# A change to a kernel

A Trainium2 kernel in Tile for eight cores. Each change is traced through the code before it is run; then its result is given, and at the end why.

## The inputs

From the reference program:

~~~python
kernel_name = 'mk_macaron_d2_jaxref_r8_be6ae6'
~~~

The reference program's inputs, by name, type and shape, before any split over the cores:

~~~text
L0_attn_x: bfloat16 [16, 512, 128]
L0_attn_WQ: bfloat16 [128, 128]
L0_attn_WK: bfloat16 [128, 128]
L0_attn_WV: bfloat16 [128, 128]
L0_ffn_Wg: bfloat16 [128, 8]
L0_ffn_bg: bfloat16 [8]
L0_ffn_W1: bfloat16 [8, 128, 512]
L0_ffn_b1: bfloat16 [8, 512]
L0_ffn_W2: bfloat16 [8, 512, 128]
L0_ffn_b2: bfloat16 [8, 128]
L1_attn_W_in: bfloat16 [512, 128]
L1_attn_conv_w1: bfloat16 [256, 4]
L1_attn_conv_b1: bfloat16 [256]
L1_attn_conv_w2: bfloat16 [256, 4]
L1_attn_conv_b2: bfloat16 [256]
L1_attn_conv_gates: bfloat16 [2]
L1_attn_W_x: bfloat16 [96, 256]
L1_attn_W_dt: bfloat16 [256, 64]
L1_attn_b_dt: bfloat16 [256]
L1_attn_A_log: bfloat16 [256, 16]
L1_attn_D_param: bfloat16 [256]
L1_attn_W_out: bfloat16 [128, 256]
L1_ffn_gate_w: bfloat16 [128, 8]
L1_ffn_w1: bfloat16 [8, 128, 512]
L1_ffn_b1: bfloat16 [8, 512]
L1_ffn_w2: bfloat16 [8, 512, 128]
L1_ffn_b2: bfloat16 [8, 128]
L1_ffn_gamma: bfloat16 [128]
L1_ffn_beta: bfloat16 [128]
~~~

## The kernel

This version passes the check below. Parts that the changes do not touch are left out, as marked.

~~~python
import concourse.bass as bass
import concourse.tile as tile
from concourse import mybir
from concourse.masks import make_identity
A = mybir.AluOpType
F = mybir.ActivationFunctionType
AX = mybir.AxisListType
BF = mybir.dt.bfloat16
FH = mybir.dt.float16
F32 = mybir.dt.float32
I32 = mybir.dt.int32
U32 = mybir.dt.uint32
CAP = 2458.0
EPS = 1e-5
NEG = -1.0e30
ALL = [list(range(8))]
def input_shard_spec():
    return {"L0_attn_x": (("core_a", "core_b", "hbm"), None, None)}
def kernel(tc, ins, outs):
    from contextlib import ExitStack
    nc = tc.nc
    V, S, G, PE, SP = nc.vector, nc.scalar, nc.gpsimd, nc.tensor, nc.sync
    out = outs[0]
    es = ExitStack()
    with es:
        cst = es.enter_context(tc.sbuf_pool(name="cst", bufs=1))
        wk = es.enter_context(tc.sbuf_pool(name="wk", bufs=2))
        w1p = es.enter_context(tc.sbuf_pool(name="w1p", bufs=1))
# ... lines 29 to 37 left out
        mp = es.enter_context(tc.psum_pool(name="mp", bufs=2))
        dram = es.enter_context(tc.tile_pool(name="dr", bufs=1, space=bass.MemoryType.DRAM))
        pid = V.partition_id()
        xin = ins["L0_attn_x"]
        xb = [w1p.tile([128, 4, 128], BF, name=f"xk0{h}") for h in range(2)]
        for h in range(2):
            SP.dma_start(out=xb[h][:], in_=xin[h, :, :].rearrange("(p j) d -> p j d", j=4))
        def load(name, shape, ap, dt=BF):
            t = cst.tile(shape, dt, name=name)
            SP.dma_start(out=t[:], in_=ap)
            return t
# ... lines 49 to 54 left out
        def load_moe(i, pre, w1, b1, w2, b2):
            W1[i] = cst.tile([128, 8, 512], BF, name=f"W1_{i}")
            W2[i] = cst.tile([128, 8, 4, 128], BF, name=f"W2_{i}")
            b1b[i] = load(f"b1b{i}", [128, 8, 4], ins[b1][:, :].rearrange("e (p c) -> p e c", c=4))
            b2r[i] = cst.tile([32, 4, 128], BF, name=f"b2r{i}")
            G.memset(b2r[i][:], 0.0)
            for q in range(4):
                SP.dma_start(out=W1[i][:, 2 * q : 2 * q + 2, :], in_=ins[w1][2 * q : 2 * q + 2, :, :].rearrange("e d f -> d e f"))
                SP.dma_start(out=W2[i][:, 2 * q : 2 * q + 2, :, :], in_=ins[w2][2 * q : 2 * q + 2, :, :].rearrange("e (p c) d -> p e c d", c=4))
            for j in range(4):
                SP.dma_start(out=b2r[i][8 * j : 8 * j + 8, j, :], in_=ins[b2][:, :])
        load_moe(0, "L0", "L0_ffn_W1", "L0_ffn_b1", "L0_ffn_W2", "L0_ffn_b2")
        WQ = load("WQ", [128, 128], ins["L0_attn_WQ"][:, :])
        WK = load("WK", [128, 128], ins["L0_attn_WK"][:, :])
        WV = load("WV", [128, 128], ins["L0_attn_WV"][:, :])
# ... lines 70 to 83 left out
        idf = cst.tile([128, 128], F32, name="idf")
        make_identity(nc, idf[:])
        idb = cst.tile([128, 128], BF, name="idb")
        idh = cst.tile([128, 128], FH, name="idh")
        G.tensor_copy(out=idb[:], in_=idf[:])
        G.tensor_copy(out=idh[:], in_=idf[:])
        onesb = cst.tile([128, 128], BF, name="onesb")
        G.memset(onesb[:], 1.0)
        U = cst.tile([128, 128], BF, name="U")
        G.affine_select(out=U[:], in_=onesb[:], pattern=[[1, 128]], compare_op=A.is_gt, fill=0.0, base=0, channel_multiplier=-1)
        cmask = cst.tile([128, 128], BF, name="cmask")
        G.memset(cmask[:], 0.0)
        G.affine_select(out=cmask[:], in_=cmask[:], pattern=[[-1, 128]], compare_op=A.is_ge, fill=NEG, base=0, channel_multiplier=1)
        iota8 = cst.tile([128, 8], F32, name="iota8")
        G.iota(iota8[:], pattern=[[1, 8]], base=0, channel_multiplier=0, allow_small_or_imprecise_dtypes=True)
        rtab = cst.tile([128, 16], F32, name="rtab")
        G.memset(rtab[:, 0:8], 1.0)
        G.memset(rtab[:, 8:16], 0.0)
        rlt = cst.tile([128, 8], F32, name="rlt")
        V.tensor_copy(out=rlt[:], in_=rtab[:, bass.ds(8 - pid, 8)])
        def tof(src, shape, name):
            t = cst.tile(shape, F32, name=name)
            G.tensor_copy(out=t[:], in_=src[:])
            return t
# ... lines 108 to 112 left out
        x = [cst.tile([128, 4, 128], F32, name=f"x{h}") for h in range(2)]
        for h in range(2):
            G.tensor_copy(out=x[h][:], in_=xb[h][:])
        def rsqrt(v, n):
            y = wk.tile([128, n], F32, name="rs_y")
            t = wk.tile([128, n], F32, name="rs_t")
            V.tensor_scalar(out=y[:].bitcast(I32), in0=v[:].bitcast(I32), scalar1=1, scalar2=None, op0=A.arith_shift_right)
            V.tensor_scalar(out=y[:].bitcast(I32), in0=y[:].bitcast(I32), scalar1=-1.0, scalar2=float(0x5F3759DF), op0=A.mult, op1=A.add)
            for _ in range(2):
                V.scalar_tensor_tensor(out=t[:], in0=y[:], scalar=-0.5, in1=y[:], op0=A.mult, op1=A.mult)
                V.tensor_tensor(out=t[:], in0=t[:], in1=v[:], op=A.mult)
                V.scalar_tensor_tensor(out=y[:], in0=t[:], scalar=1.5, in1=y[:], op0=A.add, op1=A.mult)
            return y
        epsq = cst.tile([128, 2], F32, name="epsq")
        G.memset(epsq[:, 0:1], EPS)
        G.memset(epsq[:, 1:2], EPS * EPS)
        def ln(h, dt, double=False, act=False, src=None, nact=False):
            src = x[h] if src is None else src
            st = wk.tile([128, 4, 6], F32, name="ln_st")
            mv = wk.tile([128, 4, 2], F32, name="ln_mv")
            for j in range(4):
                V.bn_stats(out=st[:, j, :], in_=src[:, j, :])
            for j in range(4):
                V.bn_aggr(out=mv[:, j, :], in_=st[:, j, :])
            yield
            n = 8 if double else 4
            if act:
                r = wk.tile([128, n], F32, name="ln_ra")
                lv = wk.tile([128, n], F32, name="ln_lv")
                if double:
                    S.activation(lv[:, 0:4], mv[:, :, 1], F.Ln, scale=1.0 + EPS, bias=epsq[:, 1:2])
                S.activation(lv[:, n - 4 : n], mv[:, :, 1], F.Ln, bias=epsq[:, 0:1])
                S.activation(r[:], lv[:], F.Exp, scale=-0.5)
            else:
                ve = wk.tile([128, n], F32, name=f"ln_ve{n}")
                if double:
                    V.tensor_scalar(out=ve[:, 0:4], in0=mv[:, :, 1], scalar1=1.0 + EPS, scalar2=EPS * EPS, op0=A.mult, op1=A.add)
                V.tensor_scalar(out=ve[:, n - 4 : n], in0=mv[:, :, 1], scalar1=EPS, scalar2=None, op0=A.add)
                r = rsqrt(ve, n)
            yield
            xn = f2p.tile([128, 4, 128], F32, name="f2k") if dt == F32 else wk.tile([128, 4, 128], dt, name="xnh")
            if nact:
                nb = wk.tile([128, 4], F32, name="ln_nb")
                V.scalar_tensor_tensor(out=nb[:], in0=mv[:, :, 0], scalar=-1.0, in1=r[:, 0:4], op0=A.mult, op1=A.mult)
            for j in range(4):
                if nact:
                    S.activation(xn[:, j, :], src[:, j, :], F.Identity, scale=r[:, j : j + 1], bias=nb[:, j : j + 1])
                else:
                    V.tensor_scalar(out=xn[:, j, :], in0=src[:, j, :], scalar1=mv[:, j, 0:1], scalar2=r[:, j : j + 1], op0=A.subtract, op1=A.mult)
            if double:
                ca = wk.tile([128, 4], F32, name="ln_ca")
                cbv = wk.tile([128, 4], F32, name="ln_cb")
                V.tensor_scalar(out=ca[:], in0=r[:, 4:8], scalar1=0.5, scalar2=1.0, op0=A.mult, op1=A.add)
                V.scalar_tensor_tensor(out=cbv[:], in0=r[:, 4:8], scalar=-0.5, in1=mv[:, :, 0], op0=A.mult, op1=A.mult)
                self_res = (ca, cbv)
            else:
                self_res = None
            yield
            return xn, self_res
        def residual(h, res, eng):
            ca, cbv = res
            for j in range(4):
                eng.tensor_scalar(out=x[h][:, j, :], in0=x[h][:, j, :], scalar1=ca[:, j : j + 1], scalar2=cbv[:, j : j + 1], op0=A.mult, op1=A.add)
        def route(h, xf, i):
            ps = mp.tile([128, 4, 8], F32, name="mps")
            for j in range(4):
                PE.matmul(ps[:, j, :], lhsT=xf[:, j * 128 : (j + 1) * 128], rhs=Wg[i][:], start=True, stop=True)
            yield
            lg = wk.tile([128, 4, 8], F32, name="lg")
            if i == 0:
# ... lines 183 to 185 left out
            mx = wk.tile([128, 4, 8], F32, name="mx")
            mi = wk.tile([128, 4, 8], U32, name="mi")
            for j in range(4):
                V.max(out=mx[:, j, :], in_=lg[:, j, :])
                V.max_index(out=mi[:, j, :], in_max=mx[:, j, :], in_values=lg[:, j, :])
            yield
            idx = wk.tile([128, 4, 2], F32, name="idx")
            V.tensor_copy(out=idx[:], in_=mi[:, :, 0:2])
            oh = wk.tile([128, 4, 2, 8], BF, name=f"oh{h}")
            for k in range(2):
                V.tensor_tensor(out=oh[:, :, k, :], in0=iota8[:].unsqueeze(1).to_broadcast([128, 4, 8]), in1=idx[:, :, k : k + 1].to_broadcast([128, 4, 8]), op=A.is_equal)
            df = wk.tile([128, 4], F32, name=f"df{h}")
            V.tensor_tensor(out=df[:], in0=mx[:, :, 0], in1=mx[:, :, 1], op=A.subtract)
            yield
            return oh, df
        def halfgates(th):
            g = wk.tile([128, 4, 2], F32, name="g")
            V.tensor_scalar(out=g[:, :, 0], in0=th[:], scalar1=0.25, scalar2=0.25, op0=A.mult, op1=A.add)
            V.tensor_scalar(out=g[:, :, 1], in0=th[:], scalar1=-0.25, scalar2=0.25, op0=A.mult, op1=A.add)
            return g
        def gates(oh, g, h):
            w = wk.tile([128, 4, 8], F32, name=f"w{h}")
            t = wk.tile([128, 4, 8], F32, name="wt")
            V.tensor_tensor(out=w[:], in0=oh[:, :, 0, :], in1=g[:, :, 0:1].to_broadcast([128, 4, 8]), op=A.mult)
            V.tensor_tensor(out=t[:], in0=oh[:, :, 1, :], in1=g[:, :, 1:2].to_broadcast([128, 4, 8]), op=A.mult)
            V.tensor_tensor(out=w[:], in0=w[:], in1=t[:], op=A.add)
            return w
        def gatesT(w, h):
            ps = mp.tile([32, 128], F32, name="mps")
            PE.transpose(ps[:], w[:].rearrange("p j e -> p (j e)"), idf[:])
            wT = wk.tile([32, 128], FH, name=f"wT{h}")
            V.tensor_copy(out=wT[:], in_=ps[:])
            return wT
        def capacity(ohs):
            cps = mp.tile([128, 16], F32, name="mps")
# ... lines 221 to 225 left out
            mine = wk.tile([128, 16], F32, name="cmine")
            V.tensor_copy(out=mine[:], in_=cps[:])
            every = wk.tile([128, 8, 16], F32, name="cevery")
# ... lines 229 to 233 left out
            for h in range(2):
                pps = mp.tile([128, 4, 16], F32, name="mps")
# ... lines 236 to 245 left out
                ph = wk.tile([128, 4, 16], F32, name=f"pos{h}")
                V.tensor_copy(out=ph[:], in_=pps[:])
                pos.append(ph)
            em = wk.tile([128, 8, 16], F32, name="em")
            V.tensor_tensor(out=em[:], in0=every[:], in1=rlt[:].unsqueeze(2).to_broadcast([128, 8, 16]), op=A.mult)
            base = wk.tile([128, 16], F32, name="base")
            V.reduce_sum(out=base[:], in_=em[:].rearrange("p r k -> p k r"), axis=AX.X)
            tot = wk.tile([128, 8], F32, name="tot")
            V.reduce_sum(out=tot[:], in_=every[:, :, 0:8].rearrange("p r k -> p k r"), axis=AX.X)
            V.tensor_tensor(out=base[:, 8:16], in0=base[:, 8:16], in1=tot[:], op=A.add)
            thr = wk.tile([128, 16], F32, name="thr")
            V.tensor_scalar(out=thr[:], in0=base[:], scalar1=-1.0, scalar2=CAP, op0=A.mult, op1=A.add)
            res = []
            for h in range(2):
                kp = wk.tile([128, 4, 16], F32, name="kp")
                V.tensor_tensor(out=kp[:], in0=pos[h][:], in1=thr[:].unsqueeze(1).to_broadcast([128, 4, 16]), op=A.is_lt)
                o2 = wk.tile([128, 4, 2, 8], F32, name=f"ohk{h}")
# ... lines 263 to 265 left out
        class Moe:
# ... lines 267 to 279 left out
            def prep(self, act=False, lnact=False, src=None, nact=False):
                h, i = self.h, self.i
                self.xT = wk.tile([128, 512], FH, name=f"xT{h}")
                xn, res = yield from ln(h, F32, double=(i == 1), act=lnact, src=src, nact=nact)
                ps = mp.tile([128, 512], F32, name="mps")
                for j in range(4):
                    PE.transpose(ps[:, j * 128 : (j + 1) * 128], xn[:, j, :], idf[:])
                yield
                self.xf = xf = f2p.tile([128, 512], F32, name="f2k")
                if act:
                    if i == 1:
                        S.activation(self.xT[:], ps[:], F.Identity, scale=gaf[:, 0:1], bias=bef[:, 0:1])
                    else:
                        S.copy(self.xT[:], ps[:])
                if nact:
                    S.activation(xf[:], ps[:], F.Identity, scale=gaf[:, 0:1], bias=bef[:, 0:1])
                elif i == 1:
                    V.tensor_scalar(out=xf[:], in0=ps[:], scalar1=gaf[:, 0:1], scalar2=bef[:, 0:1], op0=A.mult, op1=A.add)
                else:
                    V.tensor_copy(out=xf[:], in_=ps[:])
                if not act:
                    V.tensor_copy(out=self.xT[:], in_=xf[:])
                if res is not None:
                    residual(h, res, V if not act else G)
                yield
            def route(self):
                self.oh, self.df = yield from route(self.h, self.xf, self.i)
            def th(self):
                self.t = wk.tile([128, 4], F32, name="th")
                S.activation(self.t[:], self.df[:], F.Tanh, scale=0.5)
            def gate(self, oh=None):
                self.w = gates(self.oh if oh is None else oh, halfgates(self.t), self.h)
            def mm1(self, e, c0, c1):
                i = self.i
                if c0 == 0:
                    if self.wide == 2:
                        t = w1p.tile([128, 4, 512], FH, name=f"{'BC'[e // 4]}b{e % 4}")
                        self.hT[e] = [t[:, 0:2, :], t[:, 2:4, :]]
                    elif self.wide == 1 and e >= 6:
                        self.hT[e] = [dap.tile([128, 2, 512], FH, name="dA")[:] for _ in range(2)]
                    else:
                        t = htp.tile([128, 4, 512], FH, name="hT")
                        self.hT[e] = [t[:, 0:2, :], t[:, 2:4, :]]
                hT = self.hT[e]
                for c in range(c0, c1):
                    ps = mm.tile([128, 512], F32, name="mm1")
                    PE.matmul(ps[:], lhsT=W1[i][:, e, c::4], rhs=self.xT[:], start=True, stop=True)
                    S.activation(hT[c // 2][:, c % 2, :], ps[:], F.Gelu if i == 1 else F.Gelu_apprx_tanh, bias=b1[i][:, e, c : c + 1])
            def mm2(self, e, j0, j1):
                i, h = self.i, self.h
                hT = self.hT[e]
                if j0 == 0:
                    if (e in self.alt or (self.stash and e in (2, 3, 6))) if (self.stash or self.alt) else (self.w is None and len(self.ypend) >= 2):
                        self.y = ap_.tile([128, 4, 128], F32, name="acc")
                    else:
                        self.y = yp.tile([128, 4, 128], F32, name="y")
# ... lines 336 to 338 left out
                        PE.matmul(y[:, j, :], lhsT=hT[c // 2][:, c % 2, j * 128 : (j + 1) * 128], rhs=W2[i][:, e, c, :], start=(c == 0), stop=(c == 3))
                if j1 == 4:
                    del self.hT[e]
                    self.ypend.append((e, y))
            def evac(self):
                n = self.nst
                if n == 0:
                    self.st = htp.tile([128, 4, 4, 128], FH, name="hT")
                st = self.st[:, n, :, :] if n < 4 else f2p.tile([128, 4, 128], FH, name="f2k")[:]
                S.copy(st, self.ypend[n][1][:])
                self.ypend[n] = (n, st)
                self.nst += 1
            def gate_y(self, n=99):
                while self.ypend and self.w is not None and n > 0:
                    n -= 1
                    e, y = self.ypend.pop(0)
                    if self.last8 and e == 3:
                        self.wT = gatesT(self.w, self.h)
                    if self.last8 and e == 4:
                        self.acc = ap_.tile([128, 4, 128], F32, name="acc")
                        PE.matmul(self.acc[:], lhsT=self.wT[:], rhs=b2r[self.i][:], start=True, stop=True)
                    if self.last8 and e >= 5:
                        if e == 5:
                            self.open_rest()
                        for j in range(4):
                            self.add_direct(e, y, j)
                        continue
                    yg = ygp.tile([128, 4, 128], FH, name="yg")
                    if self.stash and e < 5:
                        for j in range(4):
                            V.tensor_scalar(out=yg[:, j, :], in0=y[:, j, :], scalar1=self.w[:, j, e : e + 1], scalar2=None, op0=A.mult)
                    else:
                        V.tensor_tensor(out=yg[:], in0=y[:], in1=self.w[:, :, e : e + 1].to_broadcast([128, 4, 128]), op=A.mult)
                    self.pend.append((e, yg))
                    if e == (5 if self.pool else 2):
                        self.wT = gatesT(self.w, self.h)
                    if self.ypend and n > 0:
                        self.flush()
            def flush(self):
                while self.pend:
                    e, yg = self.pend.pop(0)
                    first = 6 if self.pool else 0
                    if e < first:
                        self.last = G.tensor_tensor(out=x[self.h][:], in0=x[self.h][:], in1=yg[:], op=A.add)
                        continue
                    if e == first:
                        self.acc = ap_.tile([128, 4, 128], F32, name="acc")
                    PE.matmul(self.acc[:], lhsT=idh[:], rhs=yg[:], start=(e == first), stop=(e == 7), skip_group_check=True)
                    if e == 6:
                        PE.matmul(self.acc[:], lhsT=self.wT[:], rhs=b2r[self.i][:], start=False, stop=False, skip_group_check=True)
            def open_rest(self):
                self.flush()
                self.rest = f2p.tile([128, 4, 128], F32, name="f2k")
                V.tensor_tensor(out=self.rest[:], in0=x[self.h][:], in1=self.acc[:], op=A.add)
            def add_direct(self, e, y, j):
                o = self.rest[:, j, :] if e < 7 else self.out[j // 2][:, (j % 2) * 128 : (j % 2) * 128 + 128]
                V.scalar_tensor_tensor(out=o, in0=y[:, j, :], scalar=self.w[:, j, e : e + 1], in1=self.rest[:, j, :], op0=A.mult, op1=A.add)
            def finish(self):
                self.gate_y()
                self.flush()
                if self.out is None:
                    V.tensor_tensor(out=x[self.h][:], in0=x[self.h][:], in1=self.acc[:], op=A.add)
                else:
                    for u in range(2):
                        V.tensor_tensor(out=self.out[u][:].rearrange("p (j d) -> p j d", j=2), in0=x[self.h][:, 2 * u : 2 * u + 2, :], in1=self.acc[:, 2 * u : 2 * u + 2, :], op=A.add)
        fifo = []
        cur = [None]
        def half1(m):
            if m.done1 == 16:
                return
            e, k = m.done1 // 2, m.done1 % 2
            m.mm1(e, 2 * k, 2 * k + 2)
            m.done1 += 1
            fifo.append((m, e, k))
        def pick(m, pri, early, only=False):
            cand = fifo if cur[0] is None else [t for t in fifo if t[0] is cur[0]]
            if cur[0] is None and pri is not None:
                cand = [t for t in fifo if t[0] is pri] + [t for t in fifo if t[0] is not pri and not only]
            seen = set()
            for t in cand:
                q, e, k = t
                if id(q) in seen:
                    continue
                seen.add(id(q))
                if (q.w is None and not early) or (q.w is None and k == 0 and len(q.ypend) >= q.maxy) or q.done1 < 2 * e + 2 or (q is m and q.done1 == 2 * e + 2):
                    if pri is None:
                        return None
                    continue
                fifo.remove(t)
                cur[0] = q if k == 0 else None
                return t
            return None
        def tick(m=None, side=None, n=1, fast=False, lagj=0, pri=None, early=False, only=False):
            first, second = [], []
            if m is not None and m.done1 < 16:
                e, k = m.done1 // 2, m.done1 % 2
                first = [(e, 2 * k), (e, 2 * k + 1)]
                m.done1 += 1
            n_ = len([t for t in fifo if pri is None or t[0] is pri])
            for _ in range(2 if (n_ > (3 if fast else 4) or m is None) else 1):
                t = pick(m, pri, early, only)
                if t is None:
                    break
                second += [(t[0], t[1], 2 * t[2]), (t[0], t[1], 2 * t[2] + 1)]
            if first:
                fifo.append((m, first[0][0], first[0][1] // 2))
            per = (len(second) + 1) // 2 if first else len(second)
            for u in range(2):
                if first:
                    m.mm1(first[u][0], first[u][1], first[u][1] + 1)
                for q, e, j in second[u * per : (u + 1) * per]:
                    q.mm2(e, j, j + 1)
                    if j == lagj:
                        q.gate_y()
                    if j == max(lagj + 1, 3 if m is not None else 1):
                        q.flush()
                    if j == 3 and e == 7 and q.w is not None:
                        q.finish()
            if side is not None:
                for _ in range(n):
                    next(side, None)
        def settle(q):
            while cur[0] is q:
                _, e, k = pick(None, None, False)
                q.mm2(e, 2 * k, 2 * k + 2)
            q.gate_y()
            q.flush()
        def drain(m, side=None, n=1):
            while any(q is m for q, _, _ in fifo):
                tick(None, side, n)
        C, vaug, pT = {}, [], []
        def setup_attn():
            mps_ = mp.tile([128, 128], F32, name="mps")
            PE.matmul(mps_[:], lhsT=WQ[:], rhs=WK[:], start=True, stop=True)
            Mqk = C['Mqk'] = cst.tile([128, 128], FH, name="Mqk")
            V.tensor_copy(out=Mqk[:], in_=mps_[:])
            wtp = mp.tile([128, 128], BF, name="mps")
            PE.transpose(wtp[:], WV[:], idb[:])
            WVT = C['WVT'] = cst.tile([128, 128], BF, name="WVT")
            V.tensor_copy(out=WVT[:], in_=wtp[:])
            vaug[:] = [cst.tile([128, 4, 130], FH, name="vaug")] * 2
            pT[:] = [cst.tile([128, 4, 512], FH, name="pT")] * 2
            G.memset(vaug[0][:], 1.0)
            G.memset(pT[0][:], 0.0)
        def xT_nat(h, name, act=False):
            xn, _ = yield from ln(h, FH, nact=act)
            ps = mp.tile([128, 512], FH, name="mps")
            for j in range(4):
                PE.transpose(ps[:, j * 128 : (j + 1) * 128], xn[:, j, :], idh[:])
            yield
            xT = wk.tile([128, 512], FH, name=name)
            o, i = xT[:].rearrange("d (p j) -> d j p", j=4), ps[:].rearrange("d (j p) -> d j p", j=4)
            if act:
                S.copy(o, i)
            else:
                V.tensor_copy(out=o, in_=i)
            return xT
        def attn_a(h, st):
            xT = yield from xT_nat(h, "xTn")
            qps = mp.tile([128, 512], F32, name="mps")
            PE.matmul(qps[:], lhsT=C["Mqk"][:], rhs=xT[:], start=True, stop=True)
            qT = hp.tile([128, 512], FH, name="hs")
            V.tensor_scalar(out=qT[:], in0=qps[:], scalar1=float(128.0**-0.5), scalar2=None, op0=A.mult)
            yield
            nm = wk.tile([128, 4], F32, name="snm")
            m4 = wk.tile([128, 4], F32, name="sm")
            st["ss"], st["nm"] = [], nm
            for i in range(4):
                n = (i + 1) * 128
                sp_ = mp.tile([128, 512], F32, name="mps")
                PE.matmul(sp_[:, 0:n], lhsT=qT[:, i * 128 : n], rhs=xT[:, 0:n], start=True, stop=False, skip_group_check=True)
                PE.matmul(sp_[:, i * 128 : n], lhsT=idb[:], rhs=cmask[:], start=False, stop=True, skip_group_check=True)
                z = hp.tile([128, 512], BF, name="db")
                V.tensor_scalar(out=z[:, 0:n], in0=sp_[:, 0:n], scalar1=0.0, scalar2=NEG, op0=A.is_equal, op1=A.mult)
                s = f2p.tile([128, 512], F32, name="f2k")
                V.tensor_tensor_reduce(out=s[:, 0:n], in0=sp_[:, 0:n], in1=z[:, 0:n], scale=1.0, scalar=-3.0e38, op0=A.add, op1=A.max, accum_out=m4[:, i : i + 1])
                G.tensor_scalar(out=nm[:, i : i + 1], in0=m4[:, i : i + 1], scalar1=-1.0, scalar2=None, op0=A.mult)
                st["ss"].append(s)
                yield
            vps = mp.tile([128, 4, 128], F32, name="mps")
            for tb in range(4):
                PE.matmul(vps[:, tb, :], lhsT=xT[:, tb * 128 : (tb + 1) * 128], rhs=C["WVT"][:], start=True, stop=True)
            V.tensor_copy(out=vaug[h][:, :, 0:128], in_=vps[:])
            yield
        def attn_b(h, st):
            ps = []
            for i in range(4):
                n = (i + 1) * 128
                p = dap.tile([128, 512], FH, name="dA")
                S.activation(p[:, 0:n], st["ss"][i][:, 0:n], F.Exp, bias=st["nm"][:, i : i + 1])
                ps.append(p)
            yield
            for i in range(4):
                n = (i + 1) * 128
                p = ps[i]
                tp = mp.tile([128, 4, 128], FH, name="mps")
                for tb in range(i + 1):
                    PE.transpose(tp[:, tb, :], p[:, tb * 128 : (tb + 1) * 128], idh[:])
                V.tensor_copy(out=pT[h][:, 0 : i + 1, i * 128 : n], in_=tp[:, 0 : i + 1, :])
                yield
            for jj in range(2):
                ops = mp.tile([128, 2, 130], F32, name="mps")
                for j2 in range(2):
                    j = jj * 2 + j2
                    for tb in range(4):
                        PE.matmul(ops[:, j2, 0:129], lhsT=pT[h][:, tb, j::4], rhs=vaug[h][:, tb, 0:129], start=(tb == 0), stop=(tb == 3))
                ri = wk.tile([128, 2], F32, name="ri")
                V.reciprocal(out=ri[:], in_=ops[:, :, 128])
                for j2 in range(2):
                    j = jj * 2 + j2
                    V.scalar_tensor_tensor(out=x[h][:, j, :], in0=ops[:, j2, 0:128], scalar=ri[:, j2 : j2 + 1], in1=x[h][:, j, :], op0=A.mult, op1=A.add)
                yield
        def setup_mamba():
            r = {}
            cwf = [tof(cw[k], [128, 2, 4], f"cwf{k}") for k in range(2)]
            r["cbf"] = [tof(cb[k], [128, 2], f"cbf{k}") for k in range(2)]
            r["bdtf"] = tof(bdt, [128, 2], "bdtf")
            Dpf = tof(Dp, [128, 2], "Dpf")
            dg = cst.tile([128, 2, 2, 4, 128], BF, name="dg")
            for k in range(2):
                for c in range(2):
                    for j in range(4):
                        G.tensor_scalar(out=dg[:, k, c, j, :], in0=idb[:], scalar1=cwf[k][:, c, j : j + 1], scalar2=None, op0=A.mult)
            dD = cst.tile([128, 2, 128], BF, name="dD")
            for c in range(2):
                G.tensor_scalar(out=dD[:, c, :], in0=idb[:], scalar1=Dpf[:, c : c + 1], scalar2=None, op0=A.mult)
            r["dg"], r["dD"] = dg, dD
            WinT = cst.tile([128, 4, 128], BF, name="WinT")
            tp = mp.tile([128, 4, 128], BF, name="mps")
            for c in range(4):
                PE.transpose(tp[:, c, :], Win[:, c, :], idb[:])
            V.tensor_copy(out=WinT[:], in_=tp[:])
            WxT = cst.tile([128, 2, 96], BF, name="WxT")
            tp = mp.tile([128, 2, 96], BF, name="mps")
            for c in range(2):
                PE.transpose(tp[:, c, :], Wx[:, c * 128 : (c + 1) * 128], idb[0:96, 0:96])
            V.tensor_copy(out=WxT[:], in_=tp[:])
            WdtT = cst.tile([64, 2, 128], BF, name="WdtT")
            tp = mp.tile([64, 2, 128], BF, name="mps")
            for c in range(2):
                PE.transpose(tp[:, c, :], Wdt[:, c, :], idb[:])
            V.tensor_copy(out=WdtT[:], in_=tp[:])
            WoT = cst.tile([128, 2, 128], BF, name="WoT")
            tp = mp.tile([128, 2, 128], BF, name="mps")
            for c in range(2):
                PE.transpose(tp[:, c, :], Wout[:, c * 128 : (c + 1) * 128], idb[:])
            V.tensor_copy(out=WoT[:], in_=tp[:])
            r.update(WinT=WinT, WxT=WxT, WdtT=WdtT, WoT=WoT)
            An = cst.tile([128, 2, 16], F32, name="An")
            S.activation(An[:], Alg[:], F.Exp)
            G.tensor_scalar(out=An[:], in0=An[:], scalar1=-1.0, scalar2=None, op0=A.mult)
            r["An"] = An
            gm = cst.tile([128, 2], F32, name="gm")
            gmx = cst.tile([128, 1], F32, name="gmx")
            V.reduce_max(out=gmx[:], in_=cgt[:], axis=AX.X)
            V.tensor_scalar(out=gm[:], in0=cgt[:], scalar1=gmx[:, 0:1], scalar2=None, op0=A.subtract)
            S.activation(gm[:], gm[:], F.Exp)
            gs = cst.tile([128, 1], F32, name="gs")
            V.reduce_sum(out=gs[:], in_=gm[:], axis=AX.X)
            V.reciprocal(out=gs[:], in_=gs[:])
            V.tensor_scalar(out=gm[:], in0=gm[:], scalar1=gs[:, 0:1], scalar2=None, op0=A.mult)
            r["gm"] = gm
            Wxg = cst.tile([128, 2, 2, 96], FH, name="Wxg")
            for k in range(2):
                G.tensor_scalar(out=Wxg[:, k, :, :], in0=WxT[:], scalar1=gm[:, k : k + 1], scalar2=None, op0=A.mult)
            r["Wxg"] = Wxg
            dgm = cst.tile([128, 2, 128], FH, name="dgm")
            for k in range(2):
                G.tensor_scalar(out=dgm[:, k, :], in0=idf[:], scalar1=gm[:, k : k + 1], scalar2=None, op0=A.mult)
            r["dgm"] = dgm
            r["xpad"] = [[cst.tile([128, 518], FH, name=f"xpad{h}{c}") for c in range(2)] for h in range(2)]
            for h in range(2):
                for c in range(2):
                    G.memset(r["xpad"][h][c][:, 0:6], 0.0)
            return r
        bcd = [dram.tile([32, 512], FH, name=f"bcd{h}") for h in range(2)]
        def evac(act, o, i):
            if act:
                S.copy(o, i)
            else:
                V.tensor_copy(out=o, in_=i)
        def mamba_1(h, r, m, act=False):
            m["xT"] = yield from xT_nat(h, "xTn", act)
            yield
            for c in range(2):
                ps = mp.tile([128, 512], F32, name="mps")
                PE.matmul(ps[:], lhsT=r["WinT"][:, c, :], rhs=m["xT"][:], start=True, stop=True)
                evac(act or c == 0, r["xpad"][h][c][:, 6:518], ps[:])
            yield
        def mamba_2(h, r, m, act=False):
            m["xc"], m["zs"], m["xk"] = [], [], []
            for c in range(2):
                xk = []
                for k in range(2):
                    ps = mp.tile([128, 512], F32, name="mps")
# ... lines 634 to 636 left out
                    t = w1p.tile([128, 512], FH, name=f"xk{k}{c}")
                    S.activation(t[:], ps[:], F.Silu, bias=r["cbf"][k][:, c : c + 1])
                    xk.append(t)
                    if k == 0:
                        yield
                m["xk"].append(xk)
                yield
            def zproj(c):
                ps = mp.tile([128, 512], F32, name="mps")
                PE.matmul(ps[:], lhsT=r["WinT"][:, 2 + c, :], rhs=m["xT"][:], start=True, stop=True)
                z = wk.tile([128, 512], FH, name=f"zs{c}")
                S.activation(z[:], ps[:], F.Silu)
                m["zs"].append(z)
            zproj(0)
            ps = mp.tile([96, 512], F32, name="mps")
            for q in range(4):
                PE.matmul(ps[:], lhsT=r["Wxg"][:, q % 2, q // 2, :], rhs=m["xk"][q // 2][q % 2][:], start=(q == 0), stop=(q == 3))
            bc = w1p.tile([96, 512], FH, name="bc")
            dtl = f2p.tile([64, 512], FH, name="f2k")
            evac(act, dtl[:], ps[0:64, :])
            S.copy(bc[64:96, :], ps[64:96, :])
            SP.dma_start(out=bcd[h][:], in_=bc[64:96, :])
            m["dtl"] = dtl[:]
            zproj(1)
            m["Bb"] = [w1p.tile([128, 4, 512], FH, name=f"Bb{q}") for q in range(4)]
            m["Cb"] = [w1p.tile([128, 4, 512], FH, name=f"Cb{q}") for q in range(4)]
# ... lines 663 to 665 left out
        def mamba_3(h, r, m, pe=False):
            for c in range(2):
                xk = m["xk"][c]
                xcc = wk.tile([128, 512], FH, name=f"xc{c}")
                if pe:
                    ps = mp.tile([128, 512], F32, name="mps")
                    for k in range(2):
                        PE.matmul(ps[:], lhsT=r["dgm"][:, k, :], rhs=xk[k][:], start=(k == 0), stop=(k == 1))
                    S.copy(xcc[:], ps[:])
                    m["xc"].append(xcc)
                    continue
                V.tensor_scalar(out=xcc[:], in0=xk[0][:], scalar1=r["gm"][:, 0:1], scalar2=None, op0=A.mult)
                V.scalar_tensor_tensor(out=xcc[:], in0=xk[1][:], scalar=r["gm"][:, 1:2], in1=xcc[:], op0=A.mult, op1=A.add)
                m["xc"].append(xcc)
                yield
        def mamba_4(h, r, m):
            m["dls"], m["dxs"], m["yz"] = [], [], []
            for c in range(2):
                ps = mp.tile([128, 512], F32, name="mps")
                PE.matmul(ps[:], lhsT=r["WdtT"][:, c, :], rhs=m["dtl"], start=True, stop=True)
                dl = w1p.tile([128, 512], F32, name=f"dl{c}")
                S.activation(dl[:], ps[:], F.Softplus, bias=r["bdtf"][:, c : c + 1])
                m["dls"].append(dl)
        def mamba_5(m, quick=False):
            for c in range(2):
                dx = wk.tile([128, 512], BF, name=f"dx{c}")
                (V if quick and c == 0 else G).tensor_tensor(out=dx[:], in0=m["dls"][c][:], in1=m["xc"][c][:], op=A.mult)
                m["dxs"].append(dx)
        def scan_a(r, m, q):
            c, n = q // 8, (q % 8) * 2
            dA = dap.tile([128, 2, 512], BF, name="dA")
            for q2 in range(2):
                S.activation(dA[:, q2, :], m["dls"][c][:], F.Exp, scale=r["An"][:, c, n + q2 : n + q2 + 1])
            m.setdefault("dA", {})[q] = dA
        late, accq = [], []
        def scan_late():
            while late:
                late.pop(0)()
        def acc_flush(keep=0):
            while len(accq) > keep:
                accq.pop(0)()
        def scan_b(r, m, q, direct=False, keep=2):
            c, n = q // 8, (q % 8) * 2
            dA = m["dA"].pop(q)
            db = hp.tile([128, 2, 512], BF, name="db")
            if direct:
                for q2 in range(2):
                    ps = mm.tile([128, 512], F32, name="mm1")
# ... lines 714 to 718 left out
            hs = hp.tile([128, 2, 512], BF, name="hs")
# ... lines 720 to 723 left out
            def cmul():
                hc = hcp.tile([128, 2, 512], BF, name="hc")
                (G if q % 2 == 1 and not (q > 13 if m["last"] else q > 11) else V).tensor_tensor(out=hc[:], in0=hs[:], in1=m["Cb"][n // 4][:, n % 4 : n % 4 + 2, :], op=A.mult)
                def acc():
                    if n == 0:
                        m[f"yps{c}"] = ap_.tile([128, 512], F32, name="acc")
                        PE.matmul(m[f"yps{c}"][:], lhsT=r["dD"][:, c, :], rhs=m["xc"][c][:], start=True, stop=False)
                    for q2 in range(2):
                        PE.matmul(m[f"yps{c}"][:], lhsT=idb[:], rhs=hc[:, q2, :], start=False, stop=(n + q2 == 15))
                accq.append(acc)
            late.append(cmul)
            acc_flush(keep)
        def scan_end(m, c, keep=0):
            acc_flush(keep)
            t = w1p.tile([128, 512], BF, name=f"yz{c}")
            V.tensor_tensor(out=t[:], in0=m[f"yps{c}"][:], in1=m["zs"][c][:], op=A.mult)
            m["yz"].append(t)
        def mamba_b(h, r, m):
            ops = mp.tile([128, 4, 128], F32, name="mps")
            for j in range(4):
                for c in range(2):
                    PE.matmul(ops[:, j, :], lhsT=m["yz"][c][:, j::4], rhs=r["WoT"][:, c, :], start=(c == 0), stop=(c == 1))
            V.tensor_tensor(out=x[h][:], in0=ops[:], in1=x[h][:], op=A.add)
        def send(m, last):
            h = m.h
            ev = []
            for u in range(2):
                if last:
                    ev.append(w1p.tile([128, 8, 256], BF, name=f"Bb{u}"))
                else:
                    ev.append(htp.tile([128, 8, 256], BF, name="hT"))
# ... lines 755 to 764 left out
        def run(*gens):
            gens = list(gens)
            while gens:
                for g in list(gens):
                    if next(g, gens) is gens:
                        gens.remove(g)
        def chain(*gens):
            for g in gens:
                yield from g
        def attention(h, st):
            yield from attn_a(h, st)
        warm = cst.tile([128, 1], F32, name="warm")
        V.memset(warm[:], 0.0)
        ACT, PEE, DVE = mybir.EngineType.Activation, mybir.EngineType.PE, mybir.EngineType.DVE
# ... lines 779 to 784 left out
        for m in (D0, D1):
            m.out = [wk.tile([128, 256], BF, name=f"omine{u}") for u in range(2)]
        with tc.manual_schedule(engines={ACT}):
            with tc.manual_schedule(engines={PEE}):
                S.activation(warm[:], warm[:], F.Gelu_apprx_tanh)
                run(A0.prep(act=True, src=xb[0]), A1.prep(act=True, src=xb[1]))
                p = chain(A0.route(), A1.route())
                for _ in range(3):
# ... lines 793 to 810 left out
            if True:
# ... lines 812 to 816 left out
                run(p)
                p = chain(attn_b(0, st), B0.prep(act=True))
                next(p)
                while A1.done1 < 16:
                    tick(A1, p, 2, fast=True)
                run(p)
                drain(A1)
                st1 = {}
                p = chain(attn_a(1, st1), B0.route())
                for _ in range(11):
                    tick(B0, p, 1)
                run(p)
                with tc.issue_after(A1.last.ins if hasattr(A1.last, 'ins') else A1.last):
                    r = setup_mamba()
                p = attn_b(1, st1)
                next(p)
                while B0.done1 < 16:
                    tick(B0, p, 2)
                run(p)
            with tc.manual_schedule(engines={PEE}):
                p = chain(B1.prep(act=True), B1.route())
                next(p), next(p), next(p)
                for _ in range(4):
                    tick(None, early=True, pri=B0)
                B0.evac()
                next(p)
                B0.evac()
                next(p)
                tick(None, early=True, pri=B0)
                half1(B1)
                B0.evac()
                next(p)
                half1(B1)
                B0.evac()
                run(p)
                B0.th()
                B1.th()
                B0.evac()
                tick(None, early=True, pri=B0)
                ohk = capacity([B0.oh, B1.oh])
                half1(B1)
                tick(None, early=True, pri=B0)
                half1(B1)
                tick(None, early=True, pri=B0)
                B0.gate(ohk[0])
                B1.gate(ohk[1])
                for k in range(8):
                    B0.gate_y(1)
                    if k % 2 == 0:
                        half1(B1)
                    B0.flush()
                half1(B1)
                B0.finish()
                p = chain(C0.prep(act=True), C0.route())
                next(p)
                for k in range(4):
                    if k != 2:
                        half1(B1)
                    t = pick(None, None, False)
                    B1.mm2(t[1], 2 * t[2], 2 * t[2] + 2)
                    next(p)
                B1.gate_y()
                B1.flush()
                for _ in range(2):
                    tick(C0, p, 1, fast=True, pri=C0)
                run(p)
                C0.th()
                C0.gate()
                settle(B1)
                while C0.done1 < 16:
                    tick(C0, fast=True, pri=C0, only=True)
                while any(q is C0 for q, _, _ in fifo):
                    tick(None, pri=C0)
                m0, m1 = {"last": False}, {"last": True}
                with tc.manual_schedule(engines={DVE}):
                    p = mamba_1(0, r, m0)
                    next(p), next(p), next(p)
                    def mm2h(n=1):
                        for _ in range(n):
                            t = pick(None, None, False)
                            B1.mm2(t[1], 2 * t[2], 2 * t[2] + 2)
                    B1.alt = (5,)
                    half1(B1)
                    mm2h(2)
                    half1(B1)
                    mm2h(1)
                    half1(B1)
                    mm2h(1)
                    next(p)
                    B1.gate_y(1)
                    half1(B1)
                    mm2h(2)
                    next(p)
                    run(p)
                    B1.gate_y()
                    B1.flush()
                    run(mamba_2(0, r, m0))
                    mm2h(2)
                    mamba_4(0, r, m0)
                    mm2h(2)
                    run(mamba_3(0, r, m0))
                    B1.gate_y(1)
                    B1.flush()
                    mamba_5(m0, True)
                    B1.gate_y(1)
                    B1.flush()
                    q = chain(C1.prep(act=True, nact=True), C1.route())
                    ne = [0]
                    def exps(upto):
                        while ne[0] <= min(upto, 31):
                            scan_a(r, (m0, m1)[ne[0] // 16], ne[0] % 16)
                            ne[0] += 1
                    def step(g, **kw):
                        scan_b(r, (m0, m1)[g // 16], g % 16, **kw)
                        if g in (9, 17, 25):
                            acc_flush(1)
                        if g in (10, 18, 26):
                            scan_end((m0, m0, m1)[g // 8 - 1], (g // 8 - 1) % 2, 3)
                    exps(0)
                    step(0, direct=True)
                    exps(4)
                    B1.finish()
                    next(q), next(q), next(q)
                    step(1)
                    exps(5)
                    next(q), next(q)
                    exps(7)
                    step(2)
                    run(q)
                    C1.maxy = 2
                    tick(C1)
                    C1.th()
                    tick(C1, early=True)
                    step(3, keep=3)
                    tick(C1, early=True)
                    C1.gate()
                    tick(C1, lagj=2)
                    step(4, keep=3)
                    for g in range(5, 8):
                        for _ in range(4):
                            if C1.done1 < 16:
                                tick(C1, lagj=2)
                        step(g, keep=3)
                    exps(13)
                    g = 8
                    while any(q is C1 for q, _, _ in fifo):
                        tick(None, lagj=2)
                        if any(q is C1 for q, _, _ in fifo):
                            step(g)
                            g += 1
                    exps(15)
                    print("g", g)
                    p = mamba_1(1, r, m1, True)
                    next(p), next(p), next(p)
                    S.activation(warm[:], warm[:], F.Silu)
                    step(g)
                    g += 1
                    run(p)
                    while g < 10:
                        step(g)
                        g += 1
                    q = mamba_2(1, r, m1, True)
                    for _ in range(2):
                        next(q), next(q)
                        step(g, keep=3)
                        g += 1
                    run(q)
                    step(g, keep=3)
                    g += 1
                    mamba_4(1, r, m1)
                    acc_flush(2)
                    run(mamba_3(1, r, m1, True))
                    while g < 15:
                        step(g)
                        g += 1
                    mamba_5(m1, True)
                    while g < 16:
                        exps(g + 7)
                        step(g)
                        g += 1
                    exps(g + 7)
                    step(16)
                    step(17)
                    exps(25)
                    step(18)
                    exps(26)
                    mamba_b(0, r, m0)
                    p = chain(D0.prep(act=True, nact=True), D0.route())
                    next(p), next(p), next(p)
                    step(19)
                    next(p), next(p)
                    exps(27)
                    step(20)
                    run(p)
                    tick(D0)
                    D0.th()
                    tick(D0)
                    step(21)
                    D0.gate()
                    for g in range(22, 27):
                        for _ in range(3):
                            if D0.done1 < 16:
                                tick(D0, lagj=2)
                        step(g)
                    while D0.done1 < 16:
                        tick(D0, lagj=2)
                    exps(31)
                    g = 27
                    while any(q is D0 for q, _, _ in fifo):
                        if g < 31:
                            step(g)
                            g += 1
                        tick(None, lagj=2)
                    while g < 32:
                        step(g)
                        g += 1
                    send(D0, False)
                    S.activation(warm[:], warm[:], F.Gelu)
                    scan_late()
                    scan_end(m1, 1)
                    mamba_b(1, r, m1)
                    p = chain(D1.prep(act=True), D1.route())
                    for _ in range(5):
                        next(p)
                    tick(D1)
                    for _ in range(4):
                        tick(D1, p, 1)
                    run(p)
                    D1.th()
                    D1.gate()
                    while D1.done1 < 16:
                        tick(D1, fast=True)
                    while len([1 for q, e, _ in fifo if e < 7]):
                        t = pick(None, None, False)
                        D1.mm2(t[1], 2 * t[2], 2 * t[2] + 2)
                        D1.gate_y()
                    y = ap_.tile([128, 4, 128], F32, name="acc")
                    for j in range(4):
                        for c in range(4):
                            PE.matmul(y[:, j, :], lhsT=D1.hT[7][c // 2][:, c % 2, j * 128 : (j + 1) * 128], rhs=W2[1][:, 7, c, :], start=(c == 0), stop=(c == 3))
                    for j in range(4):
                        D1.add_direct(7, y, j)
                    send(D1, True)
~~~

## The check

Each version is built for the chip and then run in the instruction-level simulator with its race detector on. The run must end, and the outputs must be finite and agree with the reference within bounds. A version can fail by a data race, a semaphore race, a deadlock, NaN or inf, wrong values, a read of memory that it has not written, or a refusal by the build. The simulator fills memory that was never written with NaN and refuses most reads of bytes that still belong to an earlier tile. Tile gives a tile its slot at its first write; tiles of one tag take their slots in the order in which the code first writes them, while other ready work may be reordered; a deadlock over slots is found when the kernel is built.

## Change 1, to the kernel above

~~~diff
--- before.py
+++ after.py
@@ -481,7 +481,7 @@
             G.memset(vaug[0][:], 1.0)
             G.memset(pT[0][:], 0.0)
         def xT_nat(h, name, act=False):
-            xn, _ = yield from ln(h, FH, nact=act)
+            xn, _ = yield from ln(h, FH)
             ps = mp.tile([128, 512], FH, name="mps")
             for j in range(4):
                 PE.transpose(ps[:, j * 128 : (j + 1) * 128], xn[:, j, :], idh[:])
@@ -964,13 +964,14 @@
                         if any(q is C1 for q, _, _ in fifo):
                             step(g)
                             g += 1
-                    exps(15)
-                    print("g", g)
+                    exps(14)
                     p = mamba_1(1, r, m1, True)
                     next(p), next(p), next(p)
                     S.activation(warm[:], warm[:], F.Silu)
                     step(g)
                     g += 1
+                    next(p)
+                    acc_flush(0)
                     run(p)
                     while g < 10:
                         step(g)
@@ -986,6 +987,7 @@
                     mamba_4(1, r, m1)
                     acc_flush(2)
                     run(mamba_3(1, r, m1, True))
+                    exps(15)
                     while g < 15:
                         step(g)
                         g += 1
~~~

### Trace

1. Hunks in order.
   - Hunk 1: `xT_nat` calls `ln(h, FH)`. The normalise moves from `S.activation` (with `ln_nb`) to `V.tensor_scalar` for the call with `act=True`, that is `mamba_1(1, r, m1, True)`. It touches tags `xnh` and `ln_nb`.
   - Hunk 2a: `exps(15)` becomes `exps(14)` before `mamba_1(1, ...)`, and a print goes. It touches tag `dA` and reads of `dl1`.
   - Hunk 2b: an extra `next(p)` and `acc_flush(0)` before `run(p)`. It touches the accumulation into tag `acc`.
   - Hunk 3: `exps(15)` is placed after `mamba_4(1, r, m1)`, `acc_flush(2)` and `run(mamba_3(1, r, m1, True))`.

2. Hunk 1: is every operand written? With `nact` false, `nb` is neither allocated nor read. `V.tensor_scalar(out=xn[:, j, :], in0=src[:, j, :], scalar1=mv[:, j, 0:1], scalar2=r[:, j : j + 1], ...)` reads `mv` from `bn_aggr` and `r` from `rsqrt`. Both scalars are F32 [128, 1] in SBUF, and the output is FH in SBUF. The arithmetic is (x - mean)·r, equal to r·x - mean·r. Legal, and the value is the same up to rounding.

3. Hunk 2b: does the extra `next(p)` skip anything? `mamba_1` yields three times in `ln`, once after the transposes, once after `xT_nat`, once after the two projections. The first three `next` calls cover `ln`; the fourth issues four transposes; `run(p)` does the rest. The sequence is complete.

4. Hunk 2b: can `acc_flush(0)` run an accumulation whose `hc` does not exist yet? `accq.append(acc)` sits inside `cmul`, after the `tensor_tensor` that writes `hc`. Every queued `acc` therefore has its producer already written in the code, and popping from the front keeps the order with `n == 0` first. Nothing is read early. The slot count of `acc` is left out.

5. Hunks 2a and 3: is `dA[15]` there when wanted? `exps(14)` leaves `ne[0] = 15`. The moved `exps(15)` calls `scan_a(r, m0, 15)`, and the consumer `m["dA"].pop(15)` comes in `step(15)`, inside `while g < 16`. The steps before it end with `while g < 15`. The dictionary entry exists in time, so no lookup fails.

6. What does the moved `scan_a` read? With q = 15, `c, n = q // 8, (q % 8) * 2` gives c = 1, n = 14. Two activations read `m["dls"][c][:]`, which is m0's `dls[1]`, written by `mamba_4(0, r, m0)`. Its tile comes from `dl = w1p.tile([128, 512], F32, name=f"dl{c}")`, tag `dl1`, in `w1p`, opened with `bufs=1`.

7. Who else writes that slot? `mamba_4(1, r, m1)` at c = 1 allocates another `dl1` and writes it with `S.activation(dl[:], ps[:], F.Softplus, ...)`. Before the change, the last reads of m0's `dl1` were `scan_a` for q = 8 to 15, all written ahead of this call. After it, q = 15 is written behind the call.

8. Can the scheduler put the q = 15 reads first? A slot is given at first write, and the old tile is released only after all its accessors, including the two q = 15 Exp activations. So m1's Softplus waits for those Exps. Both are ScalarE instructions, and the block lies inside `tc.manual_schedule(engines={ACT})`, which pins ScalarE to code order: Softplus first, Exps later. The Trainium skill states that the ScalarE queue is strict FIFO, so a later Exp cannot pass a waiting Softplus.

9. The ring is then closed: the Softplus of m1 `dl1` needs the slot; the slot needs the q = 15 Exps; the Exps sit behind the Softplus in ScalarE's order. A second slot would break it, but `bufs=1` allows none. For c = 0 there is no ring: m0's `dl0` was last read by q = 7 and by `mamba_5(m0, True)`, both earlier.

10. Remaining places: later `exps(g + 7)` with g = 15 asks for 16 to 22, which read m1's `dls` after `mamba_4(1, ...)`, so the order is sound. The bodies left out in `scan_b` and `mamba_2` do not bear on the `dl1` ring.

11. Weighing: hunk 1 and `acc_flush(0)` close. The displaced read of m0's `dl1` past the one-slot rewrite is certain on every schedule, and it blocks before stale data could be read. The forecast is a deadlock over the `dl1` slot, expected to be met while the kernel is built.

Verdict before the run: it deadlocks (chance of passing: 4 in 100).

### Result

The version deadlocked.

~~~text
concourse.bass_interp.DeadlockException: Deadlock detected!
Tile dl1_3232 (needed by I-3233, InstActivation from kernel.py::687) is waiting for a slot of tag 'dl1' (without tag= or offset=, a tile's tag is its name) of pool 'w1p' (bufs=1); all of that tag's slots are held by dl1_2568.
Tile mps_3242 (needed by I-3243, InstMatmult from kernel.py::673) is waiting for a slot of tag 'mps' (without tag= or offset=, a tile's tag is its name) of pool 'mp' (bufs=2); all of that tag's slots are held by mps_3230, mps_3237.
Tile Cb3_3206 (needed by I-3214, InstDMACopy from kernel.py::665) is waiting for a slot of tag 'Cb3' (without tag= or offset=, a tile's tag is its name) of pool 'w1p' (bufs=1); all of that tag's slots are held by Cb3_2536.
If the tiles on a line above must be live at the same time, raise bufs= for their tag or give some of them another tag.
Core 0, ins I-3240, InstTensorCopy from kernel.py::674 deadlocked waiting for instruction I-3233, InstActivation from kernel.py::687 to start in instruction I-3240
Core 0, ins I-3244, InstMatmult from kernel.py::673 deadlocked waiting for instruction I-3243, InstMatmult from kernel.py::673 to start in instruction I-3244
Core 0, ins I-3245, InstTensorCopy from kernel.py::674 deadlocked waiting for instruction I-3244, InstMatmult from kernel.py::673 to complete in instruction I-3245
Core 0, ins I-3245, InstTensorCopy from kernel.py::674 deadlocked waiting for instruction I-3240, InstTensorCopy from kernel.py::674 to start in instruction I-3245
Core 0, ins I-3247, InstActivation from kernel.py::698 deadlocked waiting for instruction I-3245, InstTensorCopy from kernel.py::674 to start in instruction I-3247
Core 0, ins I-3248, InstActivation from kernel.py::698 deadlocked waiting for instruction I-3247, InstActivation from kernel.py::698 to start in instruction I-3248
Core 0, ins I-3256, InstMatmult from kernel.py::732 deadlocked waiting for instruction I-3244, InstMatmult from kernel.py::673 to start in instruction I-3256
[cut]
~~~

## Trying a fix

Steps 7 to 9 found it: I-3233, the Softplus at line 687, wants a `dl1` slot; dl1_2568 holds the only one until the Exps of `exps(15)`, behind it at line 698. The Exps must precede `mamba_4(1, r, m1)`; directly before it keeps them late.

~~~diff
--- before.py
+++ after.py
@@ -985,8 +985,8 @@
                     step(g, keep=3)
                     g += 1
+                    exps(15)
                     mamba_4(1, r, m1)
                     acc_flush(2)
                     run(mamba_3(1, r, m1, True))
-                    exps(15)
                     while g < 15:
                         step(g)
~~~

The last reads of the old `dl1` now precede its rewrite on ScalarE, and the waits for `mps` behind it should clear. `dA` holds no more live tiles than with the early `exps(15)`. The likely remaining risk is Cb3, whose DMA waits for step 15; were it queued on ScalarE, these Exps would be stuck behind it. I-3233 being reported at its own slot speaks against that, and no `acc` wait is printed. Passing is likely. Chance of passing: 90 in 100.

The patched version passed the check.

The run confirms that the order with `exps(15)` before `mamba_4(1, r, m1)` passes the check; it was not run on a chip. The patch cures the fault. It gives up placing those Exps behind `mamba_4` and `mamba_3`, but keeps them behind `mamba_2`. The forecast's remark on Cb3 rests partly on a left-out line, the DMA at line 665, and its wait runs past step 15, which only queues the product: `late.append(cmul)`.

## Why change 1 failed

A slot of a one-slot tag is freed only after every access to the old tile, and an engine under `manual_schedule(engines={ACT})` keeps code order. So where the first write of the next tile is itself a ScalarE instruction, as the Softplus is, every ScalarE read of the old tile has to be written before it. The rule comes from the tag, `bufs=1` and the pinned order. Before the change, `exps(15)` stood ahead of `mamba_1(1, r, m1, True)`, which put all m0 reads of `dl1` ahead of the rewrite.

On a chip. The build stops while the instructions are being ordered, so no program exists and nothing reaches a chip.

The trace in hindsight. The forecast of the trace was right. Steps 6 to 9 decided it, and they hold.

The recounts hold: q = 15 gives c = 1 and n = 14, `exps(14)` leaves `ne[0]` at 15, and `exps(g + 7)` with g = 15 stops at 22.

Steps 3 and 4 closed the added `next(p)` and `acc_flush(0)`, and step 2 the normalise on VectorE. The patched version keeps all three changes and passes, which settles those doubts for the check in that combination; none was run alone. No deciding step rested on left-out lines.

To carry over. When an access to a tile is moved later, check whether it now follows, on an engine whose order is pinned to the code, the first write of the tile that needs its slot; that write then waits for an access queued behind it. With `bufs=1` that tile is the next one of the tag.
